# A change to a kernel

A Trainium2 kernel in raw Bass. Each change is traced through the code before it is run; then its result is given, and at the end why.

## The inputs

From the reference program:

~~~python
kernel_name = 'mk_adj_preln_d2_adj_r2_7977ea'
_drawn_inputs = setup_inputs
def setup_inputs(seed: int=0):
    np.random.seed(seed)
    _w = jnp.asarray
    def _rec_inputs():
        import jax
        import jax.numpy as jnp
        _gk = jax.random.key(seed)
        x = -0.0005207 + 1.001 * jax.random.normal(jax.random.fold_in(_gk, 1), (8192, 128), jnp.float32)
        _a = jax.random.bernoulli(jax.random.fold_in(_gk, 2), 0.000976562, (8192, 8192))
        adj = _a.astype(jnp.int32)
        return (x, adj)
    x, adj = _rec_inputs()
    def _L0_gnn_setup():
        import jax, jax.numpy as jnp
        import numpy as np
        N, D, H = (4096, 128, 128)
        KEEP_RATIO = 0.5
        TEMP = 1.0
        COS_EPS = 0.0001
        NEG = -9000000000000000.0
        def _cos_normalize(x):
            n = jnp.linalg.norm(x, axis=-1, keepdims=True)
            return x / jnp.maximum(n, COS_EPS)
        key = jax.random.key(seed)
        k1, k2, k3, k4 = jax.random.split(key, 4)
        features = jax.random.normal(k1, (N, D), dtype=jnp.float32)
        adj = jax.random.randint(k2, (N, N), 0, 2, dtype=jnp.int32)
        Wq = jax.random.normal(k3, (H, D), dtype=jnp.float32) * 0.001
        Wk = jax.random.normal(k4, (H, D), dtype=jnp.float32) * 0.001
        return {'features': features, 'adj': adj, 'Wq': Wq, 'Wk': Wk}
    _L0_gnn_all = _L0_gnn_setup()
    _L0_gnn_in = {k: v for k, v in _L0_gnn_all.items() if k in ('Wq', 'Wk')}
    del _L0_gnn_all
    def _L1_gnn_setup():
        import jax, jax.numpy as jnp
        import numpy as np
        N = 4096
        D_IN = 128
        D_OUT = 128
        NEG_INF = -9000000000000000.0
        key = jax.random.key(seed)
        k1, k2, k3, k4 = jax.random.split(key, 4)
        node_features = jax.random.normal(k1, (N, D_IN), dtype=jnp.float32)
        adjacency_matrix = jax.random.randint(k2, (N, N), 0, 2, dtype=jnp.int32)
        W = jax.random.normal(k3, (D_OUT, D_IN), dtype=jnp.float32) / np.sqrt(D_IN)
        b_W = jnp.zeros((D_OUT,), dtype=jnp.float32)
        a_vec = jax.random.normal(k4, (2 * D_OUT,), dtype=jnp.float32) / np.sqrt(2 * D_OUT)
        b_a = jnp.zeros((1,), dtype=jnp.float32)
        return {'node_features': node_features, 'adjacency_matrix': adjacency_matrix, 'W': W, 'b_W': b_W, 'a_vec': a_vec, 'b_a': b_a}
    _L1_gnn_all = _L1_gnn_setup()
    _L1_gnn_in = {k: v for k, v in _L1_gnn_all.items() if k in ('W', 'b_W', 'a_vec', 'b_a')}
    del _L1_gnn_all
    return {'x': x, 'adj': adj, 'L0_gnn_Wq': _L0_gnn_in['Wq'], 'L0_gnn_Wk': _L0_gnn_in['Wk'], 'L1_gnn_W': _L1_gnn_in['W'], 'L1_gnn_b_W': _L1_gnn_in['b_W'], 'L1_gnn_a_vec': _L1_gnn_in['a_vec'], 'L1_gnn_b_a': _L1_gnn_in['b_a']}
def setup_inputs(seed=0):
    import zlib
    import numpy as np
    out = dict(_drawn_inputs(seed))
    spreads = {'L1_gnn_b_W': (0.0, 0.1)}
    factors = {}
    for name, (base, spread) in spreads.items():
        noise = np.random.default_rng([zlib.crc32(name.encode()), seed]).standard_normal(out[name].shape)
        drawn = base * np.exp(spread * noise) if base else spread * noise
        out[name] = jnp.asarray(drawn.astype(out[name].dtype))
    for name, factor in factors.items():
        out[name] = (out[name] * factor).astype(out[name].dtype)
    return out
~~~

## The kernel

This version passes the check below. Parts that the changes do not touch are left out, as marked.

~~~python
import concourse.bass as bass
from concourse import mybir
from contextlib import ExitStack
class Chain:
    def __init__(self, eng, sem):
        self.eng, self.sem, self.at, self.n = eng, sem, 0, 0
    def __call__(self, instruction):
        self.n += 1
        instruction.then_inc(self.sem, 1)
        self.eng.wait_ge(self.sem, self.at + self.n)
    def add(self, instruction):
        self.n += 1
        instruction.then_inc(self.sem, 1)
        return self.n
    def wait(self, n):
        self.eng.wait_ge(self.sem, self.at + n)
    def loop(self, i, first, per):
        self.start, self.first, self.per = self.at + self.n, first, per
        self.at, self.n = self.start + (i - first) * per, 0
    def ended(self, end):
        assert self.n == self.per, (self.n, self.per)
        self.at, self.n = self.start + (end - self.first) * self.per, 0
def peel(eng, link, first, end, body):
    before = link.n if link else 0
# ... lines 25 to 32 left out
def adjacency_layers(nc, x, adj, wq, wk, w, b_w, a_vec, b_a, out):
    fp32, fp16, bf16, i32, fp8 = mybir.dt.float32, mybir.dt.float16, mybir.dt.bfloat16, mybir.dt.int32, mybir.dt.float8e4
    ALU, ACT, AX = mybir.AluOpType, mybir.ActivationFunctionType, mybir.AxisListType
    N, D = x.shape
    P = 128
# ... lines 38 to 49 left out
    S, K = 24, 5
    QT, C = 8, 27
    NQ = T // QT
    SPAN = ((0, 4), (2, 8), (5, 11), (8, 14), (12, 18), (15, 21), (18, 24), (21, 27))
    GIVEN = (range(0, 4), range(4, 8), range(8, 11), range(11, 14), range(14, 18), range(18, 21), range(21, 24), range(24, 27))
    SETS = ((range(0, 2), range(2, 4)), (range(4, 6), range(6, 8)), (range(8, 11),), (range(11, 14),),
            (range(14, 16), range(16, 18)), (range(18, 21),), (range(21, 24),), (range(24, 27),))
    MOST, WIDE = 4, 6 * P
# ... lines 58 to 62 left out
    ROW = D + 2
    CODE, ID, OFF, REC = D, D + S, D + S + 1, D + S + 2
    EPS, COS_EPS, LEAK, KEEP = 1e-5, 1e-4, 0.2, 0.5
# ... lines 66 to 73 left out
    tab0 = nc.dram_tensor("tab0", (N + 1, ROW), fp32).ap()
    tab1 = nc.dram_tensor("tab1", (N + 1, ROW), fp32).ap()
# ... lines 76 to 87 left out
    ctx = ExitStack()
    with ctx:
        def sb(name, shape, dt=fp32):
            return ctx.enter_context(nc.sbuf_tensor(name, shape, dt))
        def sem(name):
            return ctx.enter_context(nc.semaphore(name))
# ... lines 94 to 99 left out
        column, checks = sb("column", [P, 1]), sb("checks", [P, 3 + 2 * QT])
# ... lines 101 to 105 left out
        wa = sb("wa", [P, ROW])
# ... lines 107 to 117 left out
        A_W = RING * PIECE + T * REC + (GR * K + CR) * ROW + CR * REC
# ... lines 119 to 127 left out
        G = [take(K * ROW).rearrange("p (s c) -> p s c", s=K) for _ in range(GR)]
        Gc = take(CR * ROW).rearrange("p (s c) -> p s c", s=CR)
        Ec = take(CR * REC).rearrange("p (s c) -> p s c", s=CR)
        ring_i = [r.bitcast(i32) for r in ring]
        ring8 = [r.bitcast(fp8).rearrange("p (n b) -> p n b", b=4)[:, :, 0] for r in ring]
        pos[0] = g_at
        hst = [take(TB * ROW).rearrange("p (s c) -> p s c", s=TB) for _ in range(HR)]
        hT = [take(TB * D).rearrange("p (s c) -> p s c", s=TB) for _ in range(2)]
        assert pos[0] <= g_at + (GR * K + CR) * ROW
        prod = [sb(f"prod{p}", [P, SLOTS, D]) for p in range(2)]
        qksq = [prod[p][:, 0:2 * TB, :] for p in range(2)]
        wraw = prod[0][:, 0:3, :].rearrange("p s c -> p (s c)")
        diag = [sb(f"diag{p}", [P, K, D]) for p in range(DR)]
        brow = prod[0][0:1, 3:5, :].rearrange("p s c -> p (s c)")[:, 0:D + 1]
        Wc = sb("Wc", [P, 9, P])
        W = [[Wc[:, c, :] for c in range(6)],
             [*(Wc[:, c, :] for c in range(6, 9)), *(proj[:, c * D:(c + 1) * D] for c in range(3))]]
        meanb = Wc[:, 0, :]
        R = [sb(f"R{p}", [P, WIDE]) for p in range(2)]
        score = [sb(f"score{p}", [P, SLOTS]) for p in range(2)]
        weight = [sb(f"weight{p}", [P, SLOTS]) for p in range(4)]
        h2, hT2, tw = sb("h2", [P, 2, D]), sb("hT2", [P, 2 * D]), sb("tw", [P, 2, ROW])
        bst, mv = sb("bst", [P, TB, 6]), [sb(f"mv{p}", [P, TB, 2]) for p in range(8)]
        mv2 = [sb(f"mv2{p}", [P, 2, 2]) for p in range(2)]
        lnv, root0, newton, eps = sb("lnv", [P, 2]), sb("root0", [P, 2]), sb("newton", [P, 2]), sb("eps", [P, 1])
        eps_kept = sb("eps_kept", [P, 1])
        deviation, norm = [sb(f"deviation{p}", [P, TB]) for p in range(4)], [sb(f"norm{p}", [P, 2 * TB]) for p in range(2)]
        norm2, rnorm = [sb(f"norm2{p}", [P, 2 * TB]) for p in range(2)], [sb(f"rnorm{p}", [P, 2 * TB]) for p in range(4)]
        den = [sb(f"den{p}", [P, 1]) for p in range(2)]
        top = sb("top", [P, 2, 2, TOP])
        keys = sb("keys", [P, 2, HALF])
        edge_row = R[0][0:1, 0:2 * ROW].rearrange("p (a c) -> p a c", a=2)
        FLAT = 4 * TOP
        keyi, wi = sb("keyi", [P, FLAT], i32), sb("wi", [P, FLAT], i32)
        wpos = sb("wpos", [P, 2, 2 * TOP])
        left = [sb(f"left{r}", [P, FLAT])[:, :] for r in range(ROUNDS)]
        tbit = [sb(f"tbit{r}", [P, FLAT], i32) for r in range(ROUNDS - 1)]
        expo = [sb(f"expo{r}", [P, 2, 2 * TOP], i32) for r in range(ROUNDS - 1)]
        expo.append(keyi[:, :].rearrange("p (a s) -> p a s", a=2))
        cand = sb("cand", [P, 2, ROUNDS, 2 * TOP])
        got = sb("got", [P, 2, S])
        own_fix = sb("own_fix", [P, 2])
        sel, hit = sb("sel", [P, MOST]), sb("hit", [P, MOST, S])
        ps = [ctx.enter_context(nc.psum_tensor(f"ps{i}", [P, 512], fp32))[:, :] for i in range(8)]
        keys_ps = ps[0:2]
        pv_ps, E_ps, second_ps, off_ps = ps[2:4], ps[4:6], ps[6], ps[7]
        off0_ps = ps[2]
        def spread(a, n):
            return a.unsqueeze(2).to_broadcast([P, a.shape[1], n])
        def repeat(a, n):
            return a.unsqueeze(1).to_broadcast([P, n, a.shape[1]])
        s_w, s_const, s_cpool, s_cdve = sem("weights_loaded"), sem("constants_made"), sem("pool_chain"), sem("const_chain")
        s_wt, s_edge, s_edged = sem("weights_multiplied"), sem("edge_rows_stored"), sem("edge_rows_made")
        s_asum, s_wcopied = sem("avec_summed"), sem("weights_copied")
        s_x = [sem(f"x_loaded_{b}") for b in range(8)]
        s_adj = [sem(f"adj_loaded_{r}") for r in range(RING)]
        s_piece = sem("piece_folded")
        def load_piece(sp, m):
            t, f = m // PIECES, m % PIECES
            sp.dma_start(ring_i[m % RING], adj_b[t // TB, t % TB, :, f * PIECE:(f + 1) * PIECE]).then_inc(s_adj[m % RING], 16)
        def loads_sync(sp):
            def load_x(b):
                sp.dma_start(res[:, 8 * b:8 * b + 8, :].rearrange("p (b s) c -> p b s c", s=TB),
                             x_b[:, 2 * b:2 * b + 2, :, :]).then_inc(s_x[b], 16)
            load_x(0)
            for k, m in enumerate((wq, wk, w)):
                sp.dma_start(wraw[:, k * D:(k + 1) * D], m).then_inc(s_w, 16)
            sp.dma_start(avec[:, 0:1], a_vec[D:2 * D].rearrange("(p o) -> p o", o=1)).then_inc(s_w, 16)
            sp.dma_start(avec[:, 1:2], a_vec[0:D].rearrange("(p o) -> p o", o=1)).then_inc(s_w, 16)
            sp.dma_start(bcol[:, :], b_w.rearrange("(p o) -> p o", o=1)).then_inc(s_w, 16)
            sp.dma_start(brow[:, 0:D], b_w.rearrange("(o p) -> o p", o=1)).then_inc(s_w, 16)
            sp.dma_start(brow[:, D:D + 1], b_a.rearrange("(o p) -> o p", o=1)).then_inc(s_w, 16)
            for b in range(1, 4):
                load_x(b)
            for m in range(RING):
                load_piece(sp, m)
            for b in range(4, 8):
                load_x(b)
            sp.wait_ge(s_edged, 1)
            for p, tab in enumerate((tab0, tab1)):
                sp.dma_start(tab[0:1, :], edge_row[:, p, :]).then_inc(s_edge, 16)
        def constants_gpsimd(pool):
            link = Chain(pool, s_cpool)
            link(nc.gpsimd.memset(ident[:, :], 0.0))
            nc.gpsimd.affine_select(out=ident[:, :], in_=ident[:, :], compare_op=ALU.not_equal,
                                    fill=1.0, base=0, pattern=[[-1, P]], channel_multiplier=1).then_inc(s_const, 1)
            nc.gpsimd.memset(column[:, :], 1.0).then_inc(s_const, 1)
# ... lines 215 to 233 left out
        def weights_tensor(pe):
            pe.wait_ge(s_const, 2)
            pe.wait_ge(s_w, 128)
            nc.tensor.transpose(ps[3][:, 0:D], wraw[:, 0:D], ident[:, :])
            nc.tensor.transpose(ps[3][:, D:2 * D], wraw[:, D:2 * D], ident[:, :])
            nc.tensor.matmul(ps[3][:, 2 * D:3 * D], wraw[:, D:2 * D], wraw[:, 0:D], start=True, stop=True).then_inc(s_wt, 1)
            nc.tensor.transpose(ps[7][:, 0:D], wraw[:, 2 * D:3 * D], ident[:, :])
            nc.tensor.matmul(ps[7][:, D:D + 2], wraw[:, 2 * D:3 * D], avec[:, :], start=True, stop=True)
            nc.tensor.matmul(ps[7][:, 2 * D:3 * D], column[0:1, 0:1].to_broadcast([1, P]), brow[0:1, 0:D], start=True, stop=True)
            pe.wait_ge(s_asum, 1)
            nc.tensor.matmul(ps[7][:, 3 * D:3 * D + 1], bcol[:, 0:1].to_broadcast([P, P]), asum[:, :], start=True, stop=False)
            nc.tensor.matmul(ps[7][:, 3 * D:3 * D + 1], column[0:1, 0:1].to_broadcast([1, P]), brow[0:1, D:D + 1], start=False,
                             stop=True).then_inc(s_wt, 1)
        def constants_vector(dve, link):
# ... lines 248 to 260 left out
            for b in range(BITS):
                nc.vector.tensor_scalar(fold[:, b, :], ident[:, :], float(1 << (POS + b + ONE8)), None,
                                        ALU.mult).then_inc(s_cdve, 1)
        MADE = 2 + HR + 2 + QT + BITS
        def weights_vector(dve):
# ... lines 266 to 268 left out
            nc.vector.tensor_scalar(proj[:, 0:2 * D], ps[3][:, 0:2 * D], 1.0 / KEEP, None, ALU.mult).then_inc(s_wcopied, 1)
            nc.vector.tensor_scalar(proj[:, 2 * D:3 * D], ps[3][:, 2 * D:3 * D], KEEP ** -2, None,
                                    ALU.mult).then_inc(s_wcopied, 1)
            dve.wait_ge(s_wt, 2)
            nc.vector.tensor_copy(wa[:, :], ps[7][:, 0:ROW]).then_inc(s_wcopied, 1)
            nc.vector.tensor_copy(bias[:, :], ps[7][:, 2 * D:3 * D]).then_inc(s_wcopied, 1)
            nc.vector.tensor_copy(c0[:, :], ps[7][:, 3 * D:3 * D + 1]).then_inc(s_wcopied, 1)
        COPIED = 5
        class Second:
# ... lines 278 to 298 left out
            def vector_stats(self, dve, link, i):
                dve.wait_ge(self.root, 2 * i + 2)
                link(nc.vector.tensor_tensor(newton[:, :], root0[:, :], root0[:, :], ALU.mult))
                link(nc.vector.scalar_tensor_tensor(out=newton[:, :], in0=mv2[i % 2][:, :, 1], scalar=EPS, in1=newton[:, :],
                                                    op0=ALU.add, op1=ALU.mult))
                link(nc.vector.tensor_scalar(newton[:, :], newton[:, :], -0.5, 1.5, ALU.mult, ALU.add))
                two = slice(2 * i, 2 * i + 2)
                link(nc.vector.tensor_tensor(rstd_all[:, two], newton[:, :], root0[:, :], ALU.mult))
                nc.vector.scalar_tensor_tensor(out=nb_all[:, two], in0=mv2[i % 2][:, :, 0], scalar=-1.0, in1=rstd_all[:, two],
                                               op0=ALU.mult, op1=ALU.mult).then_inc(self.stats, 1)
# ... lines 309 to 330 left out
            def tensor_pr(self, pe, i):
                pe.wait_ge(self.hT, i + 1)
                for p in range(2):
                    last = nc.tensor.matmul(second_ps[:, p * 256:p * 256 + ROW], hT2[:, p * D:(p + 1) * D], wa[:, :],
                                            start=True, stop=True)
                last.then_inc(self.pr, 1)
            def scalar_rows(self, act, i):
                act.wait_ge(self.pr, i + 1)
                if i >= 1:
                    act.wait_ge(self.stored, 16 * i)
                got_ps = second_ps.rearrange("p (s c) -> p s c", s=2)
                nc.scalar.activation(tw[:, :, 0:D + 1], got_ps[:, :, 0:D + 1], ACT.Copy).then_inc(self.rows, 1)
                nc.scalar.activation(s1_all[:, 2 * i:2 * i + 2], got_ps[:, :, D + 1], ACT.Identity,
                                     bias=c0[:, :]).then_inc(self.rows, 1)
                act.wait_ge(self.rows, 2 * i + 2)
                act.dma_start(self.rows_at(tab1, 2 * i, 2), tw[:, :, :]).then_inc(self.stored, 16)
            def all_stored(self, eng):
                eng.wait_ge(self.stored, 16 * PAIRS)
        s_var, s_dev, s_n2, s_nrm = sem("t0_variances"), sem("t0_deviations"), sem("t0_norms2"), sem("t0_norms")
        s_ln, s_h, s_tr, s_hT = sem("t0_stats"), sem("t0_h"), sem("t0_transposed"), sem("t0_hT")
        s_qk, s_k, s_sq, s_rows, s_kp = sem("t0_qk"), sem("t0_k"), sem("t0_squares"), sem("t0_rows"), sem("t0_keys")
        s_tst, s_kc, s_res0 = [sem(f"t0_stored_{p}") for p in range(HR)], sem("t0_keys_copied"), sem("t0_residuals")
        s_free, s_n, s_off = sem("keys_free"), sem("spill_counts"), sem("spill_offsets")
        s_took = sem("spill_offsets_taken")
        s_R, s_E, s_Eev, s_idx = sem("owner_mask"), sem("owner_rows"), sem("owner_rows_copied"), sem("shared_idx_written")
        s_own, s_last = sem("own_idx_written"), sem("last_own_gathered")
        s_g = [[sem(f"{tag}_gathered_{q}") for q in range(GR)] for tag in ("own", "spill")]
        s_prod, s_red, s_ex = sem("l0_products"), sem("l0_scores"), sem("l0_weights")
        s_dg, s_W, s_pv, s_fin = sem("l0_diag"), sem("l0_spill_weights"), sem("l0_weighted"), sem("l0_finished")
        s_ch0, s_flagT, s_flag, s_miss = sem("l0_chain"), sem("flag_transposed"), sem("flag_set"), sem("flag_columns")
        second = Second("second", block_rows_of)
        pos[0] = 0
        R1 = [take(WIDE) for _ in range(4)]
        mask = [take(WIDE // 2).bitcast(bf16) for _ in range(MASKS1)]
        sc = [take(K + WIDE) for _ in range(2)]
        WT = [take(WIDE).rearrange("p (s c) -> p s c", c=P) for _ in range(2)]
        outb = [take(D) for _ in range(4)]
        assert pos[0] <= RING * PIECE
        pos[0] = g_at
        GO = [take(K * ROW).rearrange("p (s c) -> p s c", s=K) for _ in range(GR1)]
        GS = take(CR1 * ROW).rearrange("p (s c) -> p s c", s=CR1)
        rest = [h2[:, p, :] for p in range(2)]
# ... lines 373 to 379 stand in the diff
        s_hm, s_mean, s_ch1 = sem("mean_h"), sem("mean_row"), sem("l1_chain")
        s_R1 = sem("l1_owner_mask")
        s_go = [*s_g[0], *s_g[1][0:GR1 - GR]]
        go_before = [16 * K * len(range(q, T, GR)) for q in range(GR)]
        go_before[(T - 1) % GR] -= 16 * (K - 3)
        go_before += [16 * sum(len(GIVEN[t % QT]) for t in range(q, T, GR)) for q in range(GR)]
        s_gs = [sem(f"l1_spill_gathered_{u}") for u in range(QT)]
        s_T, s_sc, s_ex1, s_tr1 = sem("l1_edge_scores"), sem("l1_scores"), sem("l1_exp"), sem("l1_weights_transposed")
        s_WT, s_dg1, s_pv1, s_rows1 = sem("l1_spill_weights"), sem("l1_diag"), sem("l1_weighted"), sem("l1_rows")
        s_out = [sem(f"l1_stored_{q}") for q in range(4)]
        def span(t):
            first, end = SPAN[t % QT]
            return first, end - first
        def runs(t):
            g, n = C * (t // QT) + GIVEN[t % QT][0], len(GIVEN[t % QT])
            a = min(n, CR - g % CR)
            return [(0, a, g % CR)] + ([(a, n, 0)] if a < n else [])
        def shared(t, c):
            v = t if c in GIVEN[t % QT] else t - 1
            return v, K + c - GIVEN[v % QT][0], (C * (t // QT) + c) % CR
        def paired(t):
            return sum(PAIRED) * (t // QT) + sum(PAIRED[0:t % QT])
        def sets(t):
            return sum(map(len, SETS)) * (t // QT) + sum(map(len, SETS[0:t % QT]))
        def made(t):
            return 2 * t + sum(len(runs(v)) for v in range(t))
        def red(t):
            return K * t + C * (t // QT) + GIVEN[t % QT][0]
        def spilled(t):
            return 16 * sum(len(GIVEN[v % QT]) for v in range(t % GR, t + 1, GR))
# ... lines 410 to 416 stand in the diff
            e, n = (C * (t // QT) + GIVEN[t % QT][0]) % CR1, len(GIVEN[t % QT])
            a = min(n, CR1 - e)
            return [(0, a, e)] + ([(a, n, 0)] if a < n else [])
        def spreads(t):
            return sum(len(on_ring(v)) for v in range(t))
        def masks1_scalar(act, t):
            first, n = span(t)
            r, m = R1[t % 4][:, 0:n * P], mask[t % MASKS1][:, 0:n * P]
            if t >= MASKS1:
                act.wait_ge(s_taken, taken(t - MASKS1 + 1))
            nc.scalar.activation(r, iota[:, 0:n * P], ACT.Abs, bias=middle[:, t:t + 1]).then_inc(s_R1, 1)
            act.wait_ge(s_R1, 2 * t + 1)
            nc.scalar.activation(m, r, ACT.Relu, bias=reach[:, t:t + 1], scale=OUT).then_inc(s_R1, 1)
        def lists_sync(sp):
            for t in range(T):
                sp.wait_ge(s_rows1, t + 1)
                sp.dma_start(out_b[t // TB, t % TB], outb[t % 4]).then_inc(s_out[t % 4], 16)
            for q in range(4):
                sp.wait_ge(s_out[q], 16 * (T // 4))
        def lists_gpsimd(pool):
            second.all_stored(pool)
            for t in range(T):
                (h, u), q = divmod(t, QT), t % GR1
                if t >= GR1:
                    pool.wait_ge(s_pv1, t - GR1 + 1)
                for c in GIVEN[u]:
                    pool.indirect_dma_start(
                        out=GS[:, (C * h + c) % CR1, :], out_offset=None, in_=tab1,
                        in_offset=bass.IndirectOffsetOnAxis(ap=idx_shared[:, h, c:c + 1], axis=0),
                        bounds_check=None).then_inc(s_gs[u], 16)
                for s in range(K):
                    pool.indirect_dma_start(
                        out=GO[q][:, s, :], out_offset=None, in_=tab1,
                        in_offset=bass.IndirectOffsetOnAxis(ap=idx_own[:, t, s:s + 1], axis=0),
                        bounds_check=None).then_inc(s_go[q], 16)
        def lists_tensor(pe):
            pe.wait_ge(s_hm, 1)
            nc.tensor.matmul(mean_ps[:, 0:D], hmean[:, 0:1].to_broadcast([P, P]), wa[:, 0:D], start=True,
# ... lines 455 to 464 stand in the diff
                p, (first, n) = t % 2, span(t)
                pe.wait_ge(s_ex1, t + 1)
                if t >= 1:
                    pe.wait_ge(s_WT, 2 * t)
                for c in range(n):
                    last = nc.tensor.transpose(WT_ps[c // 4][:, c % 4 * P:(c % 4 + 1) * P],
                                               sc[p][:, K + c * P:K + (c + 1) * P], ident[:, :])
                last.then_inc(s_tr1, 1)
            def weighted(t):
                p, q, h, (first, n) = t % 2, t % GR1, t // QT, span(t)
                pe.wait_ge(s_dg1, t + 1)
                pe.wait_ge(s_WT, 2 * t + 2)
                if t >= 2:
                    pe.wait_ge(s_rows1, t - 1)
                for s in range(K + n):
                    lhs = diag[p][:, s, :] if s < K else WT[p][:, s - K, :]
                    rhs = GO[q][:, s, :] if s < K else GS[:, (C * h + first + s - K) % CR1, :]
                    last = nc.tensor.matmul(out_ps[p][:, 0:ROW], lhs, rhs, start=s == 0, stop=s == K + n - 1)
                last.then_inc(s_pv1, 1)
            edge_scores(0)
            edge_scores(1)
            for t in range(T):
                transposes(t)
                if t + 2 < T:
                    edge_scores(t + 2)
                weighted(t)
        def lists_scalar(act):
            def copy_weights(t):
                p, (first, n) = t % 2, span(t)
                act.wait_ge(s_tr1, t + 1)
                if t >= 2:
                    act.wait_ge(s_pv1, t - 1)
                for b in range(2):
                    m = min(n - 4 * b, 4)
                    if m > 0:
                        last = nc.scalar.copy(WT[p][:, 4 * b:4 * b + m, :],
                                              WT_ps[b][:, 0:m * P].rearrange("p (s c) -> p s c", s=m))
                        last.then_inc(s_WT, 1 if n > 4 else 2)
            def own_weights(t):
                p, (first, n) = t % 2, span(t)
                act.wait_ge(s_sc, t + 1)
                nc.scalar.activation(sc[p][:, 0:K + n * P], sc[p][:, 0:K + n * P], ACT.Exp,
# ... lines 507 to 510 left out
                for s in range(K):
                    last = nc.scalar.activation(diag[p][:, s, :], ident[:, :], ACT.Copy, scale=sc[p][:, s:s + 1])
                last.then_inc(s_dg1, 1)
# ... lines 514 to 516 left out
                if t >= 1:
                    copy_weights(t - 1)
                if t < T:
                    own_weights(t)
                if t + AT1 < T:
                    masks1_scalar(act, t + AT1)
        def lists_vector(dve):
            link = Chain(dve, s_ch1)
            def spread_scores(t):
                h, u = divmod(t, QT)
                dve.wait_ge(s_gs[u], 16 * len(GIVEN[u]) * (h + 1))
                for a, b, e in on_ring(t):
                    nc.vector.tensor_tensor(on_diag[t % 2][:, a:b, :], repeat(ident[:, :], b - a),
                                            spread(GS[:, e:e + b - a, D], P), ALU.mult).then_inc(s_spread, 1)
            def finish(t):
                p = t % 2
                link(nc.vector.scalar_tensor_tensor(out=rest[p], in0=meanb[:, :], scalar=none_all[:, t:t + 1],
                                                    in1=res[:, t, :], op0=ALU.mult, op1=ALU.add))
                link.add(nc.vector.tensor_tensor(rest[p], rest[p], bias[:, :], ALU.add))
                dve.wait_ge(s_pv1, t + 1)
                d = share[:, p:p + 1]
                link(nc.vector.tensor_scalar(d, out_ps[p][:, ONE:ONE + 1], none_all[:, t:t + 1], None, ALU.add))
                link(nc.vector.reciprocal(d, d))
                link(nc.vector.tensor_tensor(d, d, some_all[:, t:t + 1], ALU.mult))
                if t >= 4:
                    dve.wait_ge(s_out[t % 4], 16 * (t // 4))
                nc.vector.scalar_tensor_tensor(out=outb[t % 4], in0=out_ps[p][:, 0:D], scalar=d, in1=rest[p],
                                               op0=ALU.mult, op1=ALU.add).then_inc(s_rows1, 1)
            dve.wait_ge(second.hT, PAIRS)
            nc.vector.tensor_reduce(hmean[:, :], hsum[:, :], AX.X, ALU.add).then_inc(s_hm, 1)
            dve.wait_ge(s_mean, 1)
            link(nc.vector.tensor_scalar(meanb[:, :], mean_ps[:, 0:D], 1.0 / N, None, ALU.mult))
            spread_scores(0)
            spread_scores(1)
            for t in range(T):
                p, q, (first, n) = t % 2, t % GR1, span(t)
                s1 = s1_all[:, t:t + 1]
                m = mask[t % MASKS1]
                dve.wait_ge(s_T, t + 1)
                dve.wait_ge(s_R1, 2 * t + 2)
                if t >= 2:
# ... lines 558 to 573 stand in the diff
                    finish(t - 2)
                if t + 2 < T:
                    spread_scores(t + 2)
            finish(T - 2)
            finish(T - 1)
        pos[0] = 0
        wide = take(N)
        e_d = take(N)
        adj_d = e_d.bitcast(i32)
        e_t = e_d.rearrange("p (t c) -> p t c", t=T)
        feat = take(T * ROW).rearrange("p (t c) -> p t c", t=T)
        e_c, pT = [take(512) for _ in range(2)], [take(512) for _ in range(2)]
        kT, own_d, out_d = take(D), take(D), take(D)
        CH = N // 512
        NL = 8
        class Dense:
            def __init__(self, tag, over):
                self.over = over
                self.feat, self.row = sem(f"{tag}_feat"), sem(f"{tag}_row")
                self.wide_ps, self.wide, self.adj = sem(f"{tag}_wide_ps"), sem(f"{tag}_wide"), sem(f"{tag}_adj")
                if over:
                    self.stored = sem(f"{tag}_stored")
                else:
                    self.x, self.own, self.kept = sem(f"{tag}_x"), sem(f"{tag}_own"), sem(f"{tag}_keys_kept")
                    self.k_ps, self.kT = sem(f"{tag}_k_ps"), sem(f"{tag}_kT")
                self.scores, self.exp, self.masked = sem(f"{tag}_scores"), sem(f"{tag}_exp"), sem(f"{tag}_masked")
                self.blocks, self.blocks_sb, self.summed = sem(f"{tag}_blocks"), sem(f"{tag}_blocks_sb"), sem(f"{tag}_summed")
                self.rows, self.chain = sem(f"{tag}_rows"), sem(f"{tag}_chain")
            def sync(self, sp):
                tab = tab1 if self.over else tab0
                if not self.over:
                    for b in range(NB):
                        sp.dma_start(kp_tab[b * TB * P:(b + 1) * TB * P, :].rearrange("(p s) c -> p s c", s=TB),
                                     owner[:, b * TB:(b + 1) * TB, 0:D]).then_inc(self.kept, 16)
                    sp.wait_ge(self.kept, 16 * NB)
                    for b in range(NL):
                        sp.dma_start(res[:, b * 8:(b + 1) * 8, :], x_t[:, b * 8:(b + 1) * 8, :]).then_inc(self.x, 16)
# ... lines 611 to 617 left out
                def tile(t, first):
# ... lines 619 to 624 left out
                    else:
                        sp.dma_start(own_d, kp_t[bass.ds(t, 1)].rearrange("o p c -> (o p) c")).then_inc(self.own, 16)
# ... lines 627 to 630 left out
            def tensor(self, pe):
                pe.wait_ge(self.row, 16 if self.over else NL)
                for c in range(CH):
                    if c >= 2:
                        pe.wait_ge(self.wide, c - 1)
                    if self.over:
                        last = nc.tensor.matmul(ps[c % 2], column[0:1, 0:1].to_broadcast([1, P]), e_d[0:1, c * 512:(c + 1) * 512], start=True, stop=True)
                    else:
                        for s in range(4):
                            last = nc.tensor.transpose(ps[c % 2][:, s * P:(s + 1) * P], e_t[:, 4 * c + s, :], ident[:, :])
# ... lines 641 to 643 left out
                def tile(t, first):
                    if not self.over:
                        pe.wait_ge(self.own, 16 * (t + 1))
                        nc.tensor.transpose(ps[7][:, 0:P], own_d, ident[:, :]).then_inc(self.k_ps, 1)
                        pe.wait_ge(self.kT, t + 1)
                        for c in range(CH):
                            if not first or c >= 4:
                                pe.wait_ge(self.exp, CH * t + c - 3)
                            nc.tensor.matmul(ps[c % 4], kT, wide[:, c * 512:(c + 1) * 512], start=True,
# ... lines 653 to 655 left out
                    def add_up(c):
                        pe.wait_ge(self.blocks_sb, CH * t + c + 1)
                        for s in range(4):
                            last = nc.tensor.matmul(ps[6][:, 0:D], pT[c % 2][:, s * P:(s + 1) * P], feat[:, 4 * c + s, 0:D],
                                                    start=c == 0 and s == 0, stop=c == CH - 1 and s == 3)
                        last.then_inc(self.summed, 1)
                    for c in range(CH):
                        pe.wait_ge(self.masked, t + 1 if self.over else CH * t + c + 1)
                        for s in range(4):
                            a = c * 512 + s * P
                            last = nc.tensor.transpose(ps[4 + c % 2][:, s * P:(s + 1) * P], e_d[:, a:a + P], ident[:, :])
# ... lines 667 to 672 left out
            def scalar(self, act):
                def tile(t, first):
# ... lines 675 to 677 left out
                    else:
                        for c in range(CH):
# ... lines 680 to 682 left out
                            nc.scalar.activation(e_c[c % 2], ps[c % 4], ACT.Exp).then_inc(self.exp, 1)
                    for c in range(CH):
# ... lines 685 to 687 left out
                        nc.scalar.copy(pT[c % 2], ps[4 + c % 2]).then_inc(self.blocks_sb, 1)
                peel(act, None, 0, T, tile)
                act.wait_ge(self.rows, T)
            def vector(self, dve):
                link = Chain(dve, self.chain)
                if not self.over:
                    dve.wait_ge(self.feat, 16 * NL)
                    for b in range(NL):
                        eight = slice(8 * b, 8 * b + 8)
                        nc.vector.tensor_tensor(e_t[:, eight, :], feat[:, eight, 0:D], spread(feat[:, eight, RN], D),
                                                ALU.mult).then_inc(self.row, 1)
                for c in range(CH):
                    dve.wait_ge(self.wide_ps, c + 1)
                    nc.vector.tensor_copy(wide[:, c * 512:(c + 1) * 512], ps[c % 2]).then_inc(self.wide, 1)
# ... lines 702 to 707 left out
                def first_layer(t, first):
                    dve.wait_ge(self.k_ps, t + 1)
                    nc.vector.tensor_copy(kT, ps[7][:, 0:P]).then_inc(self.kT, 1)
                    dve.wait_ge(self.adj, 16 * (t + 1))
                    for c in range(CH):
                        cols = slice(c * 512, (c + 1) * 512)
                        dve.wait_ge(self.exp, CH * t + c + 1)
                        nc.vector.tensor_tensor(e_d[:, cols], e_c[c % 2], adj_d[:, cols], ALU.mult).then_inc(self.masked, 1)
# ... lines 716 to 720 left out
                    link(nc.vector.tensor_scalar(keep, none, (1.0 - KEEP) / KEEP, 1.0, ALU.mult, ALU.add))
                    link(nc.vector.scalar_tensor_tensor(out=row(res, t), in0=row(feat, t), scalar=keep, in1=row(res, t),
                                                        op0=ALU.mult, op1=ALU.add))
                    dve.wait_ge(self.summed, CH * t + CH)
                    nc.vector.scalar_tensor_tensor(out=row(res, t), in0=ps[6][:, 0:D], scalar=den_d, in1=row(res, t),
                                                   op0=ALU.mult, op1=ALU.add).then_inc(self.rows, 1)
                def second_layer(t, first):
                    s1 = s1_all[:, bass.ds(t, 1)]
                    dve.wait_ge(self.adj, 16 * (t + 1))
                    link(nc.vector.tensor_scalar(e_d, adj_d, -1.0, DENSE_FAR, ALU.add, ALU.mult))
                    link(nc.vector.tensor_tensor(e_d, e_d, wide, ALU.add))
                    link(nc.vector.tensor_scalar(e_d, e_d, s1, None, ALU.add))
                    link(nc.vector.scalar_tensor_tensor(out=e_d, in0=e_d, scalar=LEAK, in1=e_d, op0=ALU.mult, op1=ALU.max))
                    link(nc.vector.tensor_reduce(top_s, e_d, AX.X, ALU.max))
                    nc.vector.tensor_scalar(far, top_s, -1.0, None, ALU.mult).then_inc(self.scores, 1)
# ... lines 736 to 741 left out
                    nc.vector.scalar_tensor_tensor(out=out_d, in0=ps[6][:, 0:D], scalar=den_d, in1=row(res, t),
                                                   op0=ALU.mult, op1=ALU.add).then_inc(self.rows, 1)
# ... lines 744 to 796 left out
        assert all(t <= 2 * i - 2 for at in (placed, placed_soon) for t, i in at.items())
        with nc.Block() as block:
# ... lines 799 to 807 left out
            def _(pool):
                def residuals(b):
# ... lines 810 to 813 left out
                    nc.gpsimd.tensor_tensor(owner[:, four, 0:D], owner[:, four, 0:D], spread(rk, D), ALU.mult).then_inc(s_kp, 1)
# ... lines 815 to 829 left out
                def gather_shared(t):
                    pool.wait_ge(s_idx, t + 1)
                    for c in GIVEN[t % QT]:
# ... lines 833 to 847 left out
            def _(pe):
                def transposes(b):
# ... lines 850 to 852 left out
                    for s in range(TB):
                        last = nc.tensor.transpose(ps[2 + 4 * (b % 2)][:, s * D:(s + 1) * D], hst[b % HR][:, s, 0:D],
                                                   ident[:, :])
                    last.then_inc(s_tr, 1)
                def project(b):
# ... lines 858 to 860 left out
                    for f in range(2):
                        if b >= 1:
                            pe.wait_ge(s_sq, 2 * (b - 1) + f + 1)
                        for s in range(2):
                            last = nc.tensor.matmul(ps[4 + f][:, s * 256:(s + 1) * 256], hT[b % 2][:, 2 * f + s, :],
# ... lines 866 to 869 left out
                    for s in range(TB):
                        last = nc.tensor.matmul(ps[3 + 4 * (b % 2)][:, s * D:(s + 1) * D], hT[b % 2][:, s, :],
# ... lines 872 to 886 left out
                def offsets(to, i):
# ... lines 888 to 890 left out
                    nc.tensor.matmul(to, column[:, 0:1].to_broadcast([P, P]), spilled_to[:, q, u:u + 2],
                                     start=False, stop=True).then_inc(s_off, 1)
                def owners(t):
# ... lines 894 to 896 left out
                    for g, chunks in enumerate(SETS[t % QT], sets(t)):
                        if g >= 2:
                            pe.wait_ge(s_Eev, g - 1)
                        for k, c in enumerate(chunks):
                            of = [w for w in (t, t + 1) if w <= v and c in range(*SPAN[w % QT])]
                            for w in of:
                                at = c - SPAN[w % QT][0]
                                last = nc.tensor.matmul(E_ps[g % 2][:, k * REC:(k + 1) * REC], R[w % 2][:, at * P:(at + 1) * P],
                                                        owner[:, w, :], start=w == of[0], stop=w == of[-1])
                        last.then_inc(s_E, 1)
                def weighted(t):
# ... lines 908 to 912 left out
                    for j in range(n):
                        v, s, e = shared(t, SPAN[t % QT][0] + j)
                        nc.tensor.matmul(pv_ps[p][:, 0:ROW], W[p][j], Gc[:, e, :], start=j == 0, stop=False)
                    for s in range(K):
                        last = nc.tensor.matmul(pv_ps[p][:, 0:ROW], diag[t % DR][:, s, :], G[q][:, s, :], start=False,
                                                stop=s == K - 1)
                    last.then_inc(s_pv, 1)
                def weighted_last(t):
# ... lines 921 to 923 left out
                    for j in range(n):
                        v, s, e = shared(t, SPAN[t % QT][0] + j)
                        nc.tensor.matmul(pv_ps[p][:, 0:ROW], W[p][j], Gc[:, e, :], start=j == 0, stop=False)
                    for part, (a, b) in enumerate(((0, 3), (3, K))):
                        pe.wait_ge(s_dg, t + 1 + part)
                        for s in range(a, b):
                            last = nc.tensor.matmul(pv_ps[p][:, 0:ROW], diag[t % DR][:, s, :], G[q][:, s, :], start=False,
# ... lines 931 to 989 left out
            def _(act):
# ... lines 991 to 1000 left out
                def copy_hT(b):
# ... lines 1002 to 1004 left out
                    nc.scalar.copy(hT[b % 2], ps[2 + 4 * (b % 2)].rearrange("p (s c) -> p s c", s=TB)).then_inc(s_hT, 1)
                def squares(b):
                    for f in range(2):
# ... lines 1008 to 1010 left out
                        nc.scalar.activation(qksq[b % 2][:, 4 * f:4 * f + 4, :],
                                             ps[4 + f].rearrange("p (s c) -> p s c", s=4), ACT.Square).then_inc(s_sq, 1)
                def copy_keys(b):
                    act.wait_ge(s_k, b + 1)
                    nc.scalar.copy(owner[:, TB * b:TB * b + TB, 0:D],
                                   ps[3 + 4 * (b % 2)].rearrange("p (s c) -> p s c", s=TB)).then_inc(s_kc, 1)
# ... lines 1017 to 1030 left out
                def copy_owners(t):
                    if t >= GR:
                        act.wait_ge(s_W, paired(t - GR + 1))
                    for g, chunks in enumerate(SETS[t % QT], sets(t)):
# ... lines 1035 to 1042 left out
                def scores(t, first, end):
                    p, q = t % 2, t % GR
                    for s in range(first, end):
                        if s in (0, 3):
                            act.wait_ge(s_prod, made(t) + 1 + s // 3)
                        if s >= K:
                            for k, (a, b, e) in enumerate(runs(t)):
# ... lines 1050 to 1058 left out
                def slots(t):
                    return K + len(GIVEN[t % QT])
# ... lines 1061 to 1130 left out
                def last_scores(t, first, end, n):
                    act.wait_ge(s_prod, made(t) + n)
                    for s in range(first, end):
                        if s < K:
                            norm_of = G[t % GR][:, s, RN:RN + 1]
                        else:
                            norm_of = Gc[:, shared(t, GIVEN[t % QT][s - K])[2], RN:RN + 1]
# ... lines 1138 to 1179 left out
            def _(dve):
# ... lines 1181 to 1193 left out
                def stats(b):
# ... lines 1195 to 1197 left out
                    nc.vector.scalar_tensor_tensor(out=nb_all[:, four], in0=mv[b % 8][:, :, 0], scalar=-1.0,
                                                   in1=rstd_all[:, four], op0=ALU.mult, op1=ALU.mult).then_inc(s_ln, 1)
# ... lines 1200 to 1229 left out
                def decode(i):
# ... lines 1231 to 1238 left out
                    for r in range(ROUNDS):
# ... lines 1240 to 1250 left out
                        link.add(nc.vector.scalar_tensor_tensor(out=cand[:, :, r, :], in0=expo[r][:, :, :],
                                                                scalar=float(WORDS), in1=wpos[:, :, :],
                                                                op0=ALU.mult, op1=ALU.add))
# ... lines 1254 to 1257 left out
                def compact(i):
# ... lines 1259 to 1274 left out
                    link(nc.vector.scalar_tensor_tensor(out=own_fix[:, :], in0=owner[:, two, CODE], scalar=0.0,
                                                        in1=own_code[:, two], op0=ALU.is_le, op1=ALU.mult))
# ... lines 1277 to 1289 left out
                    link.add(nc.vector.tensor_scalar(reach[:, two], of, -0.5 * OUT, 0.5 * OUT, ALU.mult, ALU.add))
                    link.add(nc.vector.scalar_tensor_tensor(out=middle[:, two], in0=of, scalar=-0.5, in1=shift[:, u:u + 2],
                                                            op0=ALU.mult, op1=ALU.add))
# ... lines 1293 to 1297 left out
                def select(t):
                    h = t // QT
                    dve.wait_ge(s_Eev, sets(t + 1))
                    for a, b, e in runs(t):
                        c, f = GIVEN[t % QT][0] + a, e + b - a
                        link.add(nc.vector.tensor_tensor(sel[:, a:b], edge_at[:, c:c + b - a], Ec[:, e:f, OFF], ALU.subtract))
                    n = len(GIVEN[t % QT])
                    link.wait(link.n)
                    link(nc.vector.tensor_tensor(hit[:, 0:n, :], repeat(slot_at[:, :], n), spread(sel[:, 0:n], S), ALU.is_equal))
                    for a, b, e in runs(t):
                        link.add(nc.vector.tensor_tensor(hit[:, a:b, :], hit[:, a:b, :], Ec[:, e:e + b - a, CODE:CODE + S],
                                                         ALU.mult))
                    link.wait(link.n)
                    c = GIVEN[t % QT][0]
                    nc.vector.tensor_reduce(idx_shared[:, h, c:c + n], hit[:, 0:n, :], AX.X, ALU.max).then_inc(s_idx, 1)
                def own_products(t):
# ... lines 1314 to 1320 left out
                    for a, b in ((0, 3), (3, K)):
                        nc.vector.tensor_tensor(prod[p][:, a:b, :], G[q][:, a:b, 0:D], repeat(owner[:, t, 0:D], b - a),
                                                ALU.mult).then_inc(s_prod, 1)
                def spill_products(t):
                    p, q = t % 2, t % GR
                    dve.wait_ge(s_g[1][q], spilled(t))
                    for a, b, e in runs(t):
                        nc.vector.tensor_tensor(prod[p][:, K + a:K + b, :], Gc[:, e:e + b - a, 0:D], Ec[:, e:e + b - a, 0:D],
                                                ALU.mult).then_inc(s_prod, 1)
                def spill_weights(t):
# ... lines 1331 to 1334 left out
                    for j in range(PAIRED[t % QT]):
                        v, s, e = shared(t, SPAN[t % QT][0] + j)
                        nc.vector.tensor_scalar(W[p][j], iota[:, p * P:(p + 1) * P], Ec[:, e, ID:ID + 1],
                                                weight[v % 4][:, s:s + 1], ALU.is_equal, ALU.mult).then_inc(s_W, 1)
                def finish(t):
# ... lines 1340 to 1342 left out
                    nc.vector.scalar_tensor_tensor(out=res[:, t, :], in0=pv_ps[p][:, 0:D], scalar=den[p][:, :],
                                                   in1=res[:, t, :], op0=ALU.mult, op1=ALU.add).then_inc(s_fin, 1)
# ... lines 1345 to 1375 left out
                for t in range(-1, T):
# ... lines 1377 to 1388 left out
                    for at in (placed, placed_soon):
                        if t in at:
                            offsets(off_ps[:, 0:2], at[t])
# ... lines 1392 to 1404 left out
                    if t == T - 2:
# ... lines 1406 to 1420 left out
                        for c, bound in enumerate((float(HALF) - 1, 0.0, 0.0)):
# ... lines 1422 to 1425 left out
                def last_own_products(t, first, end, landed, n):
                    dve.wait_ge(landed, n)
                    nc.vector.tensor_tensor(prod[t % 2][:, first:end, :], G[t % GR][:, first:end, 0:D],
                                            repeat(owner[:, t, 0:D], end - first), ALU.mult).then_inc(s_prod, 1)
# ... lines 1430 to 1450 left out
def kernel(**inputs):
# ... lines 1452 to 1461 left out
    for i, (shape, dtype) in enumerate(_OUTS):
# ... lines 1463 to 1467 left out
~~~

## The check

Each version is built for the chip and then run in the instruction-level simulator with its race detector on. The run must end, and the outputs must be finite and agree with the reference within bounds. A version can fail by a data race, a semaphore race, a deadlock, NaN or inf, wrong values, a read of memory that it has not written, or a refusal by the build. The simulator fills memory that was never written with NaN and refuses most reads of bytes that still belong to an earlier tile. The race detector takes semaphore waits and drains, with what follows from them, as order. Queue order serves between TensorE's matmuls and transposes, except in the row-tile case below; on another engine it does not order a compute instruction's write after an earlier compute instruction's read, whatever the distance. It also counts as data races, when nothing orders them, two engines on one PSUM bank and 32-partition quadrant, reads included; two matmuls from different row tiles of one tiling mode into one bank and quadrant; and two Pool instructions in which different Q7 cores both read or both write the same 16 partitions, the cores being counted from each operand's start partition. A wait on an engine's compute instruction covers its earlier compute instructions. Most reads of SBUF or PSUM bytes last written under another tensor's name are refused, padding included.

## Change 1, to the kernel above

~~~diff
--- before.py
+++ after.py
@@ -373,7 +373,7 @@
         ends = cand[:, :, :, :].rearrange("p a r s -> p (a r s)")[:, 0:T].rearrange("p (q u) -> p q u", u=QT)
         assert pos[0] - g_at <= (GR * K + CR) * ROW + CR * REC
         negm, share = sb("negm", [P, 2]), sb("share", [P, 2])
-        T_ps, WT_ps, out_ps = (ps[0], ps[1], ps[6], ps[7]), ps[2:4], ps[4:6]
+        T_ps, WT_ps, out_ps, raw_ps = (ps[0], ps[1], ps[6]), ps[2:4], ps[4:6], ps[7]
         on_diag = [prod[p][:, 0:MOST, :] for p in range(2)]
         mean_ps = ps[5]
         s_taken, s_spread = sem("l1_edge_scores_taken"), sem("l1_edge_scores_on_diagonals")
@@ -410,7 +410,7 @@
         def window(t):
             (first, n), g = span(t), GIVEN[t % QT]
             tail = g[0] - first
-            return ([(0, tail, (t - 1) % 4, first - GIVEN[(t - 1) % QT][0])] if tail else []) + [(tail, n, t % 4, 0)]
+            return ([(0, tail, (t - 1) % 3, first - GIVEN[(t - 1) % QT][0])] if tail else []) + [(tail, n, t % 3, 0)]
         def taken(t):
             return sum(len(window(v)) for v in range(t))
         def on_ring(t):
@@ -455,10 +455,10 @@
                              stop=True).then_inc(s_mean, 1)
             def edge_scores(t):
                 n = len(GIVEN[t % QT])
-                if t >= 4:
-                    pe.wait_ge(s_taken, taken(t - 2))
+                if t >= 3:
+                    pe.wait_ge(s_taken, taken(t - 1))
                 pe.wait_ge(s_spread, spreads(t + 1))
-                last = nc.tensor.matmul(T_ps[t % 4][:, 0:n * P], column[:, 0:1].to_broadcast([P, P]),
+                last = nc.tensor.matmul(T_ps[t % 3][:, 0:n * P], column[:, 0:1].to_broadcast([P, P]),
                                         on_diag[t % 2][:, 0:n, :], start=True, stop=True)
                 last.then_inc(s_T, 1)
             def transposes(t):
@@ -558,16 +558,18 @@
                     dve.wait_ge(s_tr1, t - 1)
                     dve.wait_ge(s_dg1, t - 1)
                 link.wait(link.n)
-                for a, b, bank, at in window(t):
-                    nc.vector.scalar_tensor_tensor(out=sc[p][:, K + a * P:K + b * P], in0=T_ps[bank][:, at * P:(at + b - a) * P],
-                                                   scalar=s1, in1=m[:, a * P:b * P], op0=ALU.add,
+                for k, (a, b, bank, at) in enumerate(window(t), taken(t) + 1):
+                    raw, part = raw_ps[:, 0:(b - a) * P], sc[p][:, K + a * P:K + b * P]
+                    nc.vector.scalar_tensor_tensor(out=raw, in0=T_ps[bank][:, at * P:(at + b - a) * P], scalar=s1,
+                                                   in1=m[:, a * P:b * P], op0=ALU.add,
                                                    op1=ALU.subtract).then_inc(s_taken, 1)
-                dve.wait_ge(s_taken, taken(t + 1))
+                    dve.wait_ge(s_taken, k)
+                    link(nc.vector.tensor_scalar(part, raw, LEAK, None, ALU.mult))
+                    link(nc.vector.tensor_tensor(part, raw, part, ALU.max))
                 dve.wait_ge(s_go[q], go_before[q] + 16 * K * (t // GR1 + 1))
-                link(nc.vector.tensor_scalar(sc[p][:, 0:K], GO[q][:, 0:K, D], s1, None, ALU.add))
-                whole = sc[p][:, 0:K + n * P]
-                link(nc.vector.scalar_tensor_tensor(out=whole, in0=whole, scalar=LEAK, in1=whole, op0=ALU.mult,
-                                                    op1=ALU.max))
+                own, whole = sc[p][:, 0:K], sc[p][:, 0:K + n * P]
+                link(nc.vector.tensor_scalar(own, GO[q][:, 0:K, D], s1, None, ALU.add))
+                link(nc.vector.scalar_tensor_tensor(out=own, in0=own, scalar=LEAK, in1=own, op0=ALU.mult, op1=ALU.max))
                 link(nc.vector.tensor_reduce(negm[:, p:p + 1], whole, AX.X, ALU.max))
                 nc.vector.tensor_scalar(negm[:, p:p + 1], negm[:, p:p + 1], -1.0, None, ALU.mult).then_inc(s_sc, 1)
                 if t >= 2:
~~~

### Trace

**1. The hunks in order.**
- Hunk 1 cuts `T_ps` from four banks (0, 1, 6, 7) to three (0, 1, 6) and names `ps[7]` as `raw_ps`.
- Hunk 2 changes the bank index in `window` from modulo 4 to modulo 3. Ranges and offsets stay.
- Hunk 3 makes `edge_scores` wait from t = 3 on `taken(t - 1)`, where it waited from t = 4 on `taken(t - 2)`, and write bank `t % 3`.
- Hunk 4 sends the masked sum to `raw_ps`, waits on `s_taken` for each part, and puts two linked operations per part into `sc[p]`. The single wait on `taken(t + 1)` goes. The leaky step over `whole` becomes one over `own`, which is K columns wide.

**2. Who reads which bank, with three of them.**
`edge_scores(t)` writes bank t % 3. `window(t)` gives the tail part bank (t-1) % 3 and the main part bank t % 3. Scores of tile v are thus read in windows v and v+1.

- t = 0: parts [(0,4, bank 0, 0)].
- t = 1: span (2,8), given 4..7, tail 2, parts [(0,2, bank 0, 2), (2,6, bank 1, 0)].
- t = 2: span (5,11), tail 3, parts [(0,3, bank 1, 1), (3,6, bank 2, 0)].
- t = 8: u = 0, so there is no tail and the only part is in bank 2. `edge_scores(8)` writes bank 8 % 3 = 2, which agrees.
- t = 63: u = 7, span (21,27), tail 3, previous bank 62 % 3 = 2, own bank 0.

Writer and reader indices agree everywhere. No index 3 remains in the printed code.

**3. Is the new wait strong enough for the overwrite?**
`edge_scores(t)` destroys tile t-3, whose last reader is window t-2. `taken(t - 1)` sums windows 0..t-2, so that reader is included. At t = 3, `taken(2)` = 1 + 2 = 3, and both readers of bank 0's tile 0 have incremented `s_taken` by then. At t = 4, `taken(3)` = 5 covers window 2, the last reader of tile 1 in bank 1. The increment sits on the instruction that reads `T_ps`, so it fires at completion of that read.

For t = 0, 1, 2 there is no wait, and the banks are `ps[0]`, `ps[1]`, `ps[6]`, as in the earlier tuple. Those three writes keep their place in the queue.

**4. Can the Vector engine and TensorE meet in one bank?**
While window t reads banks t % 3 and (t-1) % 3, TensorE may run `edge_scores(t + 1)`, in the third bank. `edge_scores(t + 2)` lands in (t-1) % 3, but waits for `taken(t + 1)`, which includes window t. `raw_ps` is bank 7. Beside it the lists path has WT in 2 and 3, out in 4 and 5, and mean in 5. No printed TensorE or ScalarE instruction of this layer names bank 7 any more, so its later reads by the Vector engine collide with nothing.

**5. Could the tighter wait close a cycle?**
TensorE runs edge 0, edge 1, then for each t `transposes(t)`, `edge_scores(t + 2)`, `weighted(t)`.

`transposes(t)` already waits for `s_ex1` at t+1. That needs `s_sc` at t+1, which the Vector engine raises after all of window t. The following wait on `taken(t + 1)` is therefore met on arrival.

The other wait, `spreads(t + 3)`, needs `spread_scores(t + 2)` at the end of Vector iteration t. In front of it stands `finish(t - 2)`, waiting for `s_pv1` at t-1. `weighted(t - 2)` was issued before `transposes(t)`, so it does not depend on this edge.

Middle trip t = 20: Vector iteration 20 needs `s_T` at 21, from `edge_scores(20)`. That follows `transposes(18)` and needs windows through 18 and spreads through tile 20, all issued before Vector iteration 19. Last trip: `edge_scores(63)` runs after `transposes(61)` and waits for `taken(62)`, windows 0..61. No cycle appears.

**6. The semaphore numbers.**
`enumerate(window(t), taken(t) + 1)` gives k = 1 at t = 0, then 2, 3 at t = 1, then 4, 5 at t = 2. Each part increments once and waits for its own number. The last k equals `taken(t + 1)`, so the removed wait is contained. Only the Vector engine increments `s_taken`, one instruction at a time, so no foreign increment can meet a wait. ScalarE's mask wait on `taken(t - MASKS1 + 1)` counts the same increments, and the mask is read only by the counted instruction.

**7. Hazards on `raw` and `part`.**
The masked sum writes `raw`, and `dve.wait_ge(s_taken, k)` precedes the multiply that reads it. The multiply is linked, so `part` is complete before `tensor_tensor(part, raw, part, ALU.max)`. That is linked too, so both reads of `raw` have ended before the next part overwrites it, within one t and across t. The DRAIN, which by the Trainium skill's VectorE page does not make a same-engine read-after-write safe, is nowhere relied on.

The first write into `sc[p]` comes after `s_tr1` and `s_dg1` at t-1, covering the readers of tile t-2.

**8. What did bank 7 hold before, and is the first write ordered?**
Earlier printed uses are the weights products, the odd key blocks (`ps[3 + 4 * (b % 2)]`) and `off_ps`. TensorE writes there precede `edge_scores(0)` in its queue, and Vector iteration 0 waits for `s_T` at 1. ScalarE's `copy_keys` reads belong to the first phase, and `s_R1` at 2 is raised by a layer-1 mask on that engine. The Vector engine's own reads are followed by linked waits such as `meanb`'s. The flag's transposition bank is in left-out lines. A TensorE write issued before the lists would be covered by the same `s_T` wait, but its reader cannot be checked here.

**9. Are the operands legal and do they fit?**
The widest part is 4 blocks: 4 × 128 = 512 fp32, which is 2048 bytes and exactly one bank. Parts at t % 8 = 1 are 2 and 4 blocks. At 2 they are 3 and 3, and at 7 also 3 and 3.

The masked sum has one PSUM tensor input (`T_ps`), a bf16 SBUF mask, and fp32 output to PSUM. The PSUM page permits Vector writes of 4-byte dtypes and at most one PSUM tensor input, and both hold. The maximum reads `raw` from PSUM and `part` from SBUF, again one PSUM input. No SBUF is added.

**10. The values.**
Before: max(LEAK·v, v) over K + n·128 columns. Now the same function runs on each part, and on `own` for the K own columns. The parts cover 0..n without gap (0..2 and 2..6 at t = 1). `raw` keeps fp32, and `own` is linked before the in-place step. The reduce over `whole` follows the last link, and every column of it was written in this iteration. Each `sc` column passes the leak once, so nothing is scaled twice.

**11. Weighing.**
Bank rotation, waits, counts, operand rules and arithmetic all close. The riskiest new access is the reuse of a `T_ps` bank one tile sooner, closed by `pe.wait_ge(s_taken, taken(t - 1))`. Next is the overwrite of the single `raw` bank, closed by the linked maximum. What remains is the unseen flag code's use of bank 7. The forecast is a pass.

Verdict before the run: it passes the check (chance of passing: 92 in 100).

### Result

The version passed the check. It also gave the right result on a Trainium2 chip.

## Why change 1 passed

A near version failed with a data race:

~~~text
PsumBankConflict: PSUM bank conflict (core 0): DVE READ(ps4) and the earlier PE WRITE(ps4) both use PSUM bank 4, partitions 0-31, and nothing orders them: the earlier instruction is PE instruction #2572 and engine DVE is only synchronized with PE instructions through #2554.
Prior Instruction I-9110 :  PE Matmult out=[dt.float32@ps4_set+130:[[512, 128], [1, 130]]] in=[dt.float32@arena_set+27604:[[31074, 128], [1, 130]], dt.float32@arena_set+9866:[[31074, 128], [1, 128]]] start_tensor_calc=False stop_tensor_calc=True tile_size=(128, 128) tile_position=(0, 0)  update:S[l1_weighted]++1
[cut]
~~~

From that version to this one (the hunks that bear on the fault; 2 others are left out):

~~~diff
--- before.py
+++ after.py
@@ -376,8 +374,7 @@
         assert pos[0] - g_at <= (GR * K + CR) * ROW + CR * REC
         negm, share = sb("negm", [P, 2]), sb("share", [P, 2])
-        T_ps, WT_ps, raw_ps = (ps[0], ps[1], ps[5]), ps[2:4], ps_wide
-        out_ps = [ps[4][:, 0:ROW], ps[4][:, ROW:2 * ROW]]
+        T_ps, WT_ps, out_ps, raw_ps = (ps[0], ps[1], ps[6]), ps[2:4], ps[4:6], ps[7]
         on_diag = [prod[p][:, 0:MOST, :] for p in range(2)]
-        mean_ps = ps[4][:, 2 * ROW:2 * ROW + D]
+        mean_ps = ps[5]
         s_taken, s_spread = sem("l1_edge_scores_taken"), sem("l1_edge_scores_on_diagonals")
         s_hm, s_mean, s_ch1 = sem("mean_h"), sem("mean_row"), sem("l1_chain")
~~~

The change gives the lists path a new tenant in bank 7 and rotates the edge scores through three banks, so a bank clash was the likeliest break. Two lines prevent it. `pe.wait_ge(s_taken, taken(t - 1))` holds `edge_scores(t)` until window t-2, the last reader of bank t % 3, has finished. `out_ps, raw_ps = ..., ps[4:6], ps[7]` keeps each output parity in its own bank and the Vector scratch in a third.

The near version shows what the second line prevents. Its `raw_ps` was `ps_wide`, whose definition is not printed but for which banks 6 and 7 were left, and both outputs went into bank 4: `out_ps = [ps[4][:, 0:ROW], ps[4][:, ROW:2 * ROW]]`. The message names PE I-9110, which writes `ps4_set+130` and updates `l1_weighted`: an odd tile's `weighted`. The Vector read of `ps4` is likely the even tile's `finish`. `finish(t)` waits for `s_pv1` at t+1, and of the finishes `weighted(t + 1)` waits only for `s_rows1` at t, raised by `finish(t - 1)`; its waits on `s_dg1` and `s_WT` do not cover `finish(t)` either, so the two may overlap.

Disjoint columns do not help. The deciding rule, in the message and on the Trainium skill's PSUM page, goes by bank and 32-partition quadrant. With `ps[4:6]`, `weighted(t + 1)` uses the other bank, and the next writer of the same one, `weighted(t + 2)`, waits for `s_rows1` at t+1, raised by `finish(t)`.

The trace in hindsight. The forecast was right. Steps 3 and 4 decided it: the rotation wait, with `taken(2)` = 3 and `taken(3)` = 5 on recount, and the separation of banks. Step 4 lists "out in 4 and 5" but does not trace `weighted(t + 1)` beside `finish(t)`, the pair on which the near version failed; the unchanged `s_rows1` wait with two banks closes it. Step 3 says that the first three writes "keep their place in the queue", which alone does not order another engine's earlier reads; for bank 6, `edge_scores(2)` also follows the `s_ex1` wait in `transposes(0)`. Step 8 left the bank-7 readers in left-out lines open; the simulator pass settles that for the checker, and the chip run gave the right result.

To carry over. When PSUM banks are reassigned to make room for a scratch, check every pair of engines per bank and quadrant, not per column. A double-buffered output that takes all 128 partitions needs one bank per parity where the waits let the next tile's matmul run beside the previous tile's read.
